# A change to a kernel

A Trainium2 kernel in raw Bass. Each change is traced through the code before it is run; then its result is given, and at the end why.

## The inputs

From the reference program:

~~~python
kernel_name = 'mk_gnn_resnorm_d1_gnn_r8_62d724'
~~~

The reference program's inputs, by name, type and shape:

~~~text
x: float32 [8192, 256]
src: int32 [131072]
dst: int32 [131072]
edge_attr_64: float32 [131072, 64]
L0_gnn_w_e: float32 [64, 256]
L0_gnn_b_e: float32 [256]
L0_gnn_w1: float32 [256, 256]
L0_gnn_b1: float32 [256]
L0_gnn_w2: float32 [256, 256]
L0_gnn_b2: float32 [256]
L0_gnn_bn1_g: float32 [256]
L0_gnn_bn1_b: float32 [256]
L0_gnn_in_w: float32 [768, 256]
L0_gnn_in_b: float32 [768]
L0_gnn_out_w: float32 [256, 256]
L0_gnn_out_b: float32 [256]
L0_gnn_bn2_g: float32 [256]
L0_gnn_bn2_b: float32 [256]
L0_gnn_m_w1: float32 [256, 512]
L0_gnn_m_b1: float32 [512]
L0_gnn_m_w2: float32 [512, 256]
L0_gnn_m_b2: float32 [256]
L0_gnn_bn3_g: float32 [256]
L0_gnn_bn3_b: float32 [256]
~~~

## The kernel

This version passes the check below. Parts that the changes do not touch are left out, as marked.

~~~python
from contextlib import ExitStack
import concourse.bass as bass
from concourse import mybir
fp32 = mybir.dt.float32
f32r = mybir.dt.float32r
i32 = mybir.dt.int32
ALU = mybir.AluOpType
ACT = mybir.ActivationFunctionType
AX = mybir.AxisListType
N, C, E, ED = 8192, 256, 131072, 64
H, NPG = 4, 32
DH = C // H
CC = C // 128
P = 128
TG = 8
GE = TG * P
NG = E // GE
PG = TG // 2
# ... lines 19 to 25 stand in the diff
AHEAD = 3
XB = 8
XB_ROWS = N // XB // P
XB_PAIR = 2 * XB * PG + 16
SLACK = 2
BN_SCALE = 1.0 / (1.0 + 1e-5) ** 0.5
LN_EPS = 1e-5
PER = N // NG
# ... lines 34 to 45 stand in the diff
    k = Kept()
    k.t, k.out = t, out
    k.sum_dram = nc.dram_tensor("sum_dram", (N, C), fp32, kind="Internal").ap()
    k.oT_dram = nc.dram_tensor("oT_dram", (IT, P, CC, NB), fp32, kind="Internal").ap()
    k.xb_dram = nc.dram_tensor("xb_dram", (N, C), fp32, kind="Internal").ap()
    with ExitStack() as ctx:
        def sb(name, shape, dt=fp32):
            return ctx.enter_context(nc.sbuf_tensor(name, shape, dt))
        k.bank = [ctx.enter_context(nc.psum_tensor(f"bank{n}", [P, 512], fp32)) for n in range(6)]
        k.EA, k.G = k.bank[0:3], k.bank[3:5]
        k.both = ctx.enter_context(nc.psum_tensor("both", [P, 1024], fp32))
        k.X = [k.both[:, 0:512], k.bank[5], k.both[:, 512:1024]]
        k.aggT = sb("aggT", [P, CC, N])
        k.ident, k.iota = sb("ident", [P, P]), sb("iota", [P, P])
        k.even, k.eps = sb("even", [P, 1]), sb("eps", [P, 1])
        k.vecT = sb("vecT", [P, NV])
        k.s12 = sb("s12", [P, 8])
        k.c0, k.c3, k.mb1 = sb("c0", [P, CC]), sb("c3", [P, CC]), sb("mb1", [P, 4])
# ... lines 64 to 71 left out
        k.iwT, k.owT = sb("iwT", [P, CC, 3 * C]), sb("owT", [P, CC, C])
        k.w1, k.w2 = sb("w1", [P, CC, C]), sb("w2", [P, CC, C])
        k.m1, k.m2 = sb("m1", [P, CC, 2 * C]), sb("m2", [P, 4, C])
# ... lines 75 to 79 left out
        k.xT = sb("xT", [P, 3, CC, NB])
        k.qT, k.kT = sb("qT", [P, CC, NB]), sb("kT", [P, CC, NB])
        k.vn = sb("vn", [P, 2, C])
        k.dif, k.ex = sb("dif", [P, 2 * H, NPG]), sb("ex", [P, 2 * H, NPG])
        k.prob, k.probT = sb("prob", [P, 2 * H, NPG]), sb("probT", [P, 2 * H, P])
        k.mx, k.sm, k.rs = sb("mx", [P, 2 * H]), sb("sm", [P, 2 * H]), sb("rs", [P, 2 * H])
        k.oT = sb("oT", [P, 2, CC, NB])
        k.h1, k.o, k.z = sb("h1", [P, CC, NB]), sb("o", [P, CC, NB]), sb("z", [P, CC, NB])
        k.h2 = sb("h2", [P, 4, NB])
# ... lines 89 to 97 left out
def program(nc, k):
    t, EA, G, X = k.t, k.EA, k.G, k.X
    aggT, ident, vecT, s12 = k.aggT, k.ident, k.vecT, k.s12
    xg, ea, mh, ml, onehot = k.xg, k.ea, k.mh, k.ml, k.onehot
    with ExitStack() as ctx:
# ... lines 103 to 106 left out
        s_we, s_vec, s_in, s_ow, s_w1, s_w2, s_m1, s_m2, s_gam = (
            sem(f"s_{n}_loaded") for n in ("we", "vectors", "in_w", "out_w", "w1", "w2",
# ... lines 109 to 111 left out
        s_xadd, s_xbst = sem("s_be_added"), [sem(f"s_xb_stored_{n}") for n in range(2)]
# ... lines 113 to 116 left out
        s_bias = sem("s_biases_made")
        s_ea = [sem(f"s_edge_attr_{n}") for n in range(NEA)]
        s_xg = [sem(f"s_gathered_{n}") for n in range(NX)]
        s_seedv = sem("s_x_b_e_seeded")
        s_seed, s_prod, s_mh, s_ml = (sem(n) for n in ("s_x_seeded", "s_ea_product", "s_msg_high",
                                                       "s_msg_low"))
        s_hot, s_seg, s_agg, s_aggT, s_added = (sem(n) for n in (
            "s_onehot", "s_pair_summed", "s_agg_copied", "s_agg_transposed", "s_agg_added"))
        s_pre = [sem(f"s_agg_preloaded_{n}") for n in range(2)]
        s_xT = [sem(f"s_xT_loaded_{n}") for n in range(3)]
        s_q, s_qc, s_kk, s_kc, s_v, s_vc = (sem(n) for n in (
            "s_q", "s_q_copied", "s_k", "s_k_copied", "s_v", "s_v_copied"))
        s_sc, s_dif, s_exp, s_prob, s_soft = (sem(n) for n in (
            "s_scores", "s_scores_shifted", "s_exp", "s_probs", "s_softmax_chain"))
        s_av, s_oc = sem("s_attention_out"), sem("s_attention_out_copied")
        s_ost = [sem(f"s_oT_stored_{n}") for n in range(2)]
        s_p1, s_h1, s_p2, s_o, s_z = (sem(n) for n in ("s_w1_product", "s_h1", "s_w2_product",
                                                       "s_out_made", "s_z"))
        s_p3, s_h2, s_p4 = sem("s_m1_product"), sem("s_h2"), sem("s_m2_product")
        s_xn = [sem(f"s_x_rows_{n}") for n in range(2)]
        s_r, s_st, s_mv, s_log, s_root, s_rs, s_y = (sem(n) for n in (
# ... lines 138 to 145 left out
        def _(sp):
            def load_ea(n):
                if n >= NEA:
                    sp.wait_ge(s_prod, 2 * (n - NEA) + 2)
                sp.dma_start(ea[:, n % NEA, :], t["ea"][n, :, :]).then_inc(s_ea[n % NEA], 16)
            def load_xT(i):
                if i >= 3:
                    sp.wait_ge(s_o, i - 2)
                    sp.wait_ge(s_v, i - 2)
                sp.dma_start(k.xT[:, i % 3, :, :], t["xT"][i, :, :, :]).then_inc(s_xT[i % 3], 16)
            def preload(i):
                if i >= 2:
                    sp.wait_ge(s_pre[i % 2], 16 * (i // 2))
                sp.dma_start(aggT[:, :, i * NB:(i + 1) * NB],
                             t["xT"][i, :, :, :]).then_inc(s_pre[i % 2], 16)
            sp.dma_start(k.srcs[:, 0:8 * TG], t["srcs"][:, 0:8 * TG]).then_inc(s_src, 16)
            sp.dma_start(k.dst_g[:, :], t["dst_g"]).then_inc(s_dstg, 16)
            load_ea(0)
            sp.dma_start(k.dst_p[:, :, :], t["dst_p"]).then_inc(s_dstp, 16)
            sp.dma_start(k.srcs[:, 8 * TG:], t["srcs"][:, 8 * TG:]).then_inc(s_src2, 16)
            load_ea(1)
            load_xT(0)
            for i in range(AHEAD):
# ... lines 169 to 171 left out
            def load_part(m):
                if m >= 2:
                    sp.wait_ge(s_xbst[m % 2], 16 * (m // 2))
# ... lines 175 to 208 stand in the diff
            def stored():
                for n in range(2):
                    sp.wait_ge(s_out[n], 16 * (IT // 2))
                    sp.wait_ge(s_ost[n], 16 * (IT // 2))
# ... lines 213 to 218 left out
        def _(pool):
            nc.gpsimd.memset(ident[:, :], 0.0).then_inc(s_ident, 1)
            pool.wait_ge(s_ident, 1)
            nc.gpsimd.affine_select(out=ident[:, :], in_=ident[:, :], compare_op=ALU.not_equal,
# ... lines 223 to 228 left out
            for q in range(NP):
# ... lines 230 to 233 left out
                if q == XB_PAIR:
                    for n in range(2):
                        pool.wait_ge(s_xbst[n], 16 * (XB // 2))
                if NX <= q < XB_PAIR + NX:
                    pool.wait_ge(s_seedv, q - NX + 1)
                if q >= XB_PAIR + NX:
                    pool.wait_ge(s_seed, q - NX + 1 - XB_PAIR)
                for n in range(2):
                    at = 2 * q + n
# ... lines 243 to 251 left out
        def _(act):
# ... lines 253 to 255 left out
            act.dma_start(vecT[:, :], t["vec"]).then_inc(s_vec, 16)
            act.dma_start(k.iwT[:, :, :], t["in_w"]).then_inc(s_in, 16)
            act.dma_start(k.gammas[:, :, :], t["gammas"]).then_inc(s_gam, 16)
            act.dma_start(k.owT[:, :, :], t["out_w"]).then_inc(s_ow, 16)
            act.dma_start(k.w1[:, :, :], t["w1"]).then_inc(s_w1, 16)
            act.dma_start(k.w2[:, :, :], t["w2"]).then_inc(s_w2, 16)
            act.dma_start(k.m1[:, :, :], t["m1"]).then_inc(s_m1, 16)
# ... lines 263 to 269 stand in the diff
                nc.scalar.activation(mh[:, q % 4, :], EA[q % 3][:, :], ACT.Relu
                                     ).then_inc(s_mh, 1)
            def copy_agg(n):
                act.wait_ge(s_seg, 4 * n + 4)
                nc.scalar.copy(k.agg[:, :], G[n % 2][:, 0:C]).then_inc(s_agg, 1)
            def biased(to, of, bias, func):
                for c in range(CC):
# ... lines 277 to 350 stand in the diff
        @block.vector
        def _(dve):
# ... lines 353 to 358 left out
            def seed(q):
                dve.wait_ge(s_xg[q % NX], 32 * (q // NX + 1))
                if q < 3:
                    dve.wait_ge(s_set, 1)
                else:
                    dve.wait_ge(s_ml, q - 2)
                nc.vector.tensor_tensor(
                    EA[q % 3][:, :].rearrange("p (t c) -> p t c", c=C),
                    k.be_rows[:, :].unsqueeze(1).to_broadcast([P, 2, C]),
                    xg[:, q % NX, :].rearrange("p (t c) -> p t c", c=C), ALU.add
                ).then_inc(s_seedv, 1)
# ... lines 370 to 393 left out
            nc.vector.tensor_scalar(bad, bad, float(-PER * SLACK), None, ALU.is_lt)
            step_of(nc.vector.tensor_scalar(off, off, float(AHEAD * NB - (GI - 1) * PER - P), None,
# ... lines 396 to 402 left out
            step_of(nc.vector.tensor_tensor(
                k.rel[:, :, :], k.dst_p[:, :, :],
                X[0][:, 0:P].unsqueeze(2).to_broadcast([P, NG, TG]), ALU.subtract))
            nc.vector.tensor_copy(k.base_i[:, :], X[0][:, 0:P])
# ... lines 407 to 414 stand in the diff
                    dve.wait_ge(s_m2, 16)
                    for n, (w, blocks) in enumerate(((k.w2, CC), (k.owT, CC), (k.m2, 4))):
                        ins = nc.vector.scalar_tensor_tensor(
                            w[:, :, :], w[:, :, :], BN_SCALE,
                            k.gammas[:, n:n + 1, :].to_broadcast([P, blocks, C]),
                            ALU.mult, ALU.mult)
                    ins.then_inc(s_scaled, 1)
                    dve.wait_ge(s_vec, 16)
                    for n, v in enumerate((V_G1, V_G2, V_G3)):
# ... lines 424 to 430 stand in the diff
                                            ALU.mult)
                    nc.vector.tensor_tensor(k.fold[:, :], s12[:, 2:4], vecT[:, V_OB:V_OB + 2],
                                            ALU.mult)
                    step_of(nc.vector.tensor_tensor(k.c3[:, :], vecT[:, V_A1:V_A1 + 2],
                                                    vecT[:, V_A2:V_A2 + 2], ALU.add))
                    settle()
# ... lines 437 to 443 stand in the diff
                                            ).then_inc(s_c0, 1)
                    dve.wait_ge(s_c0, 1)
                    step_of(nc.vector.tensor_tensor(k.c3[:, :], k.c0[:, :],
                                                    vecT[:, V_MB2:V_MB2 + 2], ALU.add))
                    settle()
                    step_of(nc.vector.tensor_tensor(k.c3[:, :], k.c3[:, :], s12[:, 4:6], ALU.mult))
# ... lines 450 to 456 stand in the diff
            def low(q):
                dve.wait_ge(s_mh, q + 1)
                nc.vector.scalar_tensor_tensor(ml[:, q % 4, :], EA[q % 3][:, :], 0.0,
                                               mh[:, q % 4, :].bitcast(fp32), ALU.max,
                                               ALU.subtract).then_inc(s_ml, 1)
            def add_be(n):
                m, half = n // 2, n % 2
                dve.wait_ge(s_xrow[m % 2], 16 * (m // 2 + 1))
                part = k.xrow[:, m % 2, :, half * P:(half + 1) * P]
                nc.vector.tensor_tensor(
                    part, G[half][:, 3 * P:4 * P].unsqueeze(1).to_broadcast([P, XB_ROWS, P]), part,
                    ALU.add).then_inc(s_xadd, 1)
            def make_onehot(n):
                nc.vector.tensor_tensor(
# ... lines 471 to 481 stand in the diff
                        dve.wait_ge(s_pre[m], 16)
                block = n // GI + AHEAD - 1
                if n % GI == 0 and block < IT:
                    dve.wait_ge(s_pre[block % 2], 16 * (block // 2 + 1))
                window = aggT[:, :, bass.ds(at, P)]
# ... lines 487 to 496 stand in the diff
                    ins.then_inc(s_soft, 1)
                    dve.wait_ge(s_soft, 4 * i + 1)
                    for g in quarter:
                        ins = nc.vector.tensor_tensor(
# ... lines 501 to 507 stand in the diff
                    nc.vector.reciprocal(k.rs[:, :], k.sm[:, :]).then_inc(s_soft, 1)
                    dve.wait_ge(s_soft, 4 * i + 3)
                    nc.vector.tensor_tensor(k.prob[:, :, :], k.ex[:, :, :],
                                            k.rs[:, :].unsqueeze(2).to_broadcast([P, 2 * H, NPG]),
                                            ALU.mult).then_inc(s_soft, 1)
                    dve.wait_ge(s_soft, 4 * i + 4)
                    for g in quarter:
# ... lines 515 to 540 stand in the diff
                    ins.then_inc(s_st, 1)
                    dve.wait_ge(s_st, j + 1)
# ... lines 543 to 552 stand in the diff
                    nc.vector.scalar_tensor_tensor(k.fix[:, :], var, LN_EPS, k.fix[:, :],
                                                   ALU.add, ALU.mult).then_inc(s_rs, 1)
                    dve.wait_ge(s_rs, 3 * j + 2)
                    nc.vector.scalar_tensor_tensor(k.rstd[:, :], k.fix[:, :], 1.5, k.root[:, :],
                                                   ALU.add, ALU.mult).then_inc(s_rs, 1)
# ... lines 558 to 560 left out
                    for b in range(2):
                        ins = nc.vector.tensor_scalar(k.y[:, j % 2, b, :], k.r[:, b, :],
# ... lines 563 to 589 stand in the diff
                general_vector(nc, k, g, dve)
        @block.tensor
        def _(pe):
            def product(to, blocks, stationary, moving, start=True, stop=True):
                for c in range(blocks):
                    ins = nc.tensor.matmul(to, stationary(c), moving(c),
                                           start=start and c == 0, stop=stop and c == blocks - 1)
                return ins
            pe.wait_ge(s_ident, 2)
            for b in EA:
                for n in range(4):
                    ins = nc.tensor.matmul(b[:, n * P:(n + 1) * P], ident[:, :], ident[:, :],
# ... lines 602 to 604 left out
            nc.tensor.transpose(X[0][:, 0:P], k.lohi[:, 2:3].to_broadcast([P, P]), ident[:, :])
            nc.tensor.transpose(X[0][:, P:2 * P], k.lohi[:, 3:4].to_broadcast([P, P]), ident[:, :]
                                ).then_inc(s_baseT, 1)
# ... lines 608 to 615 stand in the diff
                    pe.wait_ge(s_seed, 2 * d + 2 - XB_PAIR)
                for two in range(2):
                    for pair in range(2):
                        rows = slice(pair * ED, (pair + 1) * ED)
                        at = (2 * h + two) * P
                        ins = nc.tensor.matmul(EA[(2 * d + pair) % 3][:, two * C:(two + 1) * C],
                                               ea[rows, n % NEA, at:at + P], k.we[rows, :],
                                               start=False, stop=True,
                                               skip_group_check=True)
# ... lines 625 to 631 stand in the diff
                                               half[:, q % 4, two * C:(two + 1) * C],
                                               start=j == 0 and two == 0 and half is mh,
# ... lines 634 to 646 stand in the diff
                        ins = product(X[2][:, b:b + 1], CC,
# ... lines 648 to 654 stand in the diff
                        ins = product(X[2][:, 4 + b:5 + b], CC,
# ... lines 656 to 687 stand in the diff
                            at, c = DH * (h % 2), h // 2
                            col = (2 * b + c) * P
                            ins = nc.tensor.matmul(X[2 * (h % 2)][:, col:col + P],
# ... lines 691 to 698 stand in the diff
                            ins = nc.tensor.matmul(X[1][at:at + DH, col:col + P],
                                                   k.vn[:, b, h * DH:(h + 1) * DH],
                                                   k.probT[:, H * (h % 2) + 2 * b + h // 2, :],
# ... lines 702 to 771 stand in the diff
class General:
    TILES, BLOCKS = E // P, N // P
    def __init__(self, sem):
# ... lines 775 to 780 left out
        self.turn, self.block, self.blockT, self.placed, self.wl = (sem(n) for n in (
            "s_general_turn", "s_block_loaded", "s_block_transposed", "s_block_placed",
            "s_we_rows"))
        self.nl, self.p1, self.h1, self.p2, self.o, self.z = (sem(n) for n in (
            "s_g_loaded", "s_g_w1", "s_g_h1", "s_g_w2", "s_g_out", "s_g_z"))
        self.p3, self.h2, self.p4, self.norm, self.y, self.out = (sem(n) for n in (
# ... lines 787 to 796 left out
        b.dst_f, b.to_f, b.earlier = (rows[:, 4, n:n + 1] for n in range(3))
        b.src_i, b.dst_i, b.to_i = (k.dst_g[:, n:n + 1] for n in range(3))
        return b
def general_sync(nc, k, g, sp):
# ... lines 801 to 810 left out
        for to, of in ((b.src_i, t["src"]), (b.dst_i, t["dst"])):
# ... lines 812 to 831 left out
    sp.wait_ge(g.out, 16 * IT + 16)
def general_pool(nc, k, g, pool):
# ... lines 834 to 840 left out
    with pool.Fori(0, g.TILES) as n:
        pool.wait_ge(g.load, 48 * n + 48)
        pool.sem_inc(g.turn, 1)
# ... lines 844 to 848 left out
        pool.sem_inc(g.turn, 1)
# ... lines 850 to 854 left out
def general_scalar(nc, k, g, act):
    b, X = General.buffers(k), k.X
# ... lines 857 to 859 left out
    with act.Fori(0, IT) as j:
# ... lines 861 to 864 left out
        ins.then_inc(g.h1, 1)
# ... lines 866 to 874 left out
        ins.then_inc(g.h2, 1)
# ... lines 876 to 879 left out
        nc.scalar.activation(k.root[:, :], k.logv[:, :], ACT.Exp, scale=-0.5).then_inc(g.root, 1)
def general_vector(nc, k, g, dve):
    b, X, bank = General.buffers(k), k.X, k.bank
# ... lines 883 to 886 left out
    with dve.Fori(0, g.TILES) as n:
        dve.wait_ge(g.load, 48 * n + 48)
        dve.sem_inc(g.turn, 1)
# ... lines 890 to 895 left out
        nc.vector.tensor_tensor(b.same_low, b.same, b.below, ALU.mult).then_inc(g.chain, 1)
        dve.wait_ge(g.chain, 4 * n + 2)
        nc.vector.tensor_reduce(b.earlier, b.same_low, AX.X, ALU.max).then_inc(g.chain, 1)
# ... lines 899 to 905 left out
        nc.vector.tensor_tensor(b.msg, bank[2][:, 0:C], b.rows_x, ALU.add).then_inc(g.msg, 1)
# ... lines 907 to 910 left out
        nc.vector.tensor_tensor(b.rows_s, bank[3][:, 0:C], b.rows_s, ALU.add).then_inc(g.new, 1)
# ... lines 912 to 918 left out
    with dve.Fori(0, IT) as j:
        dve.wait_ge(g.p2, j + 1)
        dve.sem_inc(g.turn, 1)
# ... lines 922 to 931 left out
        dve.sem_inc(g.turn, 1)
# ... lines 933 to 936 left out
        dve.sem_inc(g.turn, 1)
# ... lines 938 to 942 left out
        nc.vector.scalar_tensor_tensor(k.fix[:, :], k.root[:, :], -0.5, k.root[:, :], ALU.mult,
                                       ALU.mult).then_inc(g.norm, 1)
# ... lines 945 to 948 left out
        nc.vector.scalar_tensor_tensor(k.rstd[:, :], k.fix[:, :], 1.5, k.root[:, :], ALU.add,
                                       ALU.mult).then_inc(g.norm, 1)
# ... lines 951 to 955 left out
def general_tensor(nc, k, g, pe):
    b, X, bank, ident = General.buffers(k), k.X, k.bank, k.ident
    pe.wait_ge(g.we, 32)
    pe.wait_ge(g.wl, 2)
    with pe.Fori(0, g.TILES) as n:
        pe.wait_ge(g.dst, n + 1)
        nc.tensor.transpose(bank[1][:, 0:P], b.dst_f.to_broadcast([P, P]), ident[:, :])
        nc.tensor.transpose(bank[0][0:ED, 0:P], b.feat, ident[:, :]).then_inc(g.T, 1)
# ... lines 964 to 975 left out
    def product(to, blocks, stationary, moving, start=True, stop=True):
        for c in range(blocks):
            ins = nc.tensor.matmul(to, stationary(c), moving(c), start=start and c == 0,
                                   stop=stop and c == blocks - 1)
        return ins
    pe.wait_ge(g.placed, g.BLOCKS + 1)
    with pe.Fori(0, IT) as j:
        pe.wait_ge(g.nl, 48 * j + 48)
        pe.sem_inc(g.turn, 1)
# ... lines 985 to 989 left out
        pe.wait_ge(g.h1, j + 1)
        pe.sem_inc(g.turn, 1)
        for n in range(CC):
            to = X[1][:, n * NB:(n + 1) * NB]
# ... lines 994 to 999 left out
        pe.sem_inc(g.turn, 1)
# ... lines 1001 to 1004 left out
        pe.wait_ge(g.h2, j + 1)
        pe.wait_ge(g.z, j + 1)
        pe.sem_inc(g.turn, 1)
        for n in range(2):
            row = slice(n * P, (n + 1) * P)
            to = X[2][:, n * C:(n + 1) * C]
# ... lines 1011 to 1053 left out
~~~

## The check

Each version is built for the chip and then run in the instruction-level simulator with its race detector on. The run must end, and the outputs must be finite and agree with the reference within bounds. A version can fail by a data race, a semaphore race, a deadlock, NaN or inf, wrong values, a read of memory that it has not written, or a refusal by the build. The simulator fills memory that was never written with NaN and refuses most reads of bytes that still belong to an earlier tile.

## Change 1, to the kernel above

~~~diff
--- before.py
+++ after.py
@@ -19,7 +19,8 @@
 NP = NG * PG
 IT = 32
 GI = NG // IT
-PI = GI * PG
+TI = GI * PG // 2
+ND = NP // 2
 NB = N // IT
 NX = 8
 NEA = 3
@@ -34,12 +35,14 @@
 V_INB, V_B1, V_B2, V_G1, V_A1, V_OB, V_G2, V_A2, V_MB1, V_MB2, V_G3, V_A3 = (
     0, 6, 8, 10, 12, 14, 16, 18, 20, 24, 26, 28)
 NV = 30
-NODE_STEPS = 20
-LAST_START = 4 * (NG - 1) + 11
-NODE_START = [PI * (j + 2) for j in range(IT - 1)] + [LAST_START]
-SLOTS = LAST_START + NODE_STEPS
-def nodes_in(slot):
-    return [(j, slot - at) for j, at in enumerate(NODE_START) if 0 <= slot - at < NODE_STEPS]
+NODE_TURNS = 13
+LAST_START = ND + 2
+NODE_START = [TI * (j + 2) + 1 for j in range(IT - 1)] + [LAST_START]
+TURNS = LAST_START + NODE_TURNS
+def nodes_in(turn):
+    return [(j, turn - at) for j, at in enumerate(NODE_START) if 0 <= turn - at < NODE_TURNS]
+def heads_in(turn):
+    return [(i, turn - TI * i) for i in range(IT) if 0 <= turn - TI * i < 2 * TI]
 class Kept:
     pass
 def gnn_layer(nc, t, out):
@@ -175,34 +178,35 @@
                 sp.dma_start(k.xrow[:, m % 2, :, :], x_parts[m, :, :, :]).then_inc(s_xrow[m % 2], 16)
             for m in range(2):
                 load_part(m)
-            for slot in range(SLOTS):
-                i, p = slot // PI, slot % PI
-                if slot % PG == 2 and slot // PG + 2 < NG:
-                    load_ea(slot // PG + 2)
-                m = slot // (2 * PG)
-                if slot % (2 * PG) == 7 and m < XB:
+            for turn in range(TURNS):
+                i, p = turn // TI, turn % TI
+                if turn % 2 == 1 and turn // 2 + 2 < NG:
+                    load_ea(turn // 2 + 2)
+                m = turn // 4
+                if turn % 4 == 3 and m < XB:
                     sp.wait_ge(s_xadd, 2 * m + 2)
                     sp.dma_start(xb_parts[m, :, :, :], k.xrow[:, m % 2, :, :]
                                  ).then_inc(s_xbst[m % 2], 16)
-                if slot % (2 * PG) == 2 and 2 <= m + 1 < XB:
+                if turn % 4 == 1 and 2 <= m + 1 < XB:
                     load_part(m + 1)
-                if p == 3 and 1 <= i <= IT:
-                    sp.wait_ge(s_oc, i)
-                    sp.dma_start(k.oT_dram[i - 1, :, :, :], k.oT[:, (i - 1) % 2, :, :]
-                                 ).then_inc(s_ost[(i - 1) % 2], 16)
-                if p == 6 and i + AHEAD < IT:
+                if p == 3 and i + AHEAD < IT:
                     preload(i + AHEAD)
-                if p == 12 and i + 1 < IT:
+                if p == 5 and i + 1 < IT:
                     load_xT(i + 1)
-                for j, step in nodes_in(slot):
-                    if step == 5:
+                for h, step in heads_in(turn):
+                    if step == 12:
+                        sp.wait_ge(s_oc, h + 1)
+                        sp.dma_start(k.oT_dram[h, :, :, :], k.oT[:, h % 2, :, :]
+                                     ).then_inc(s_ost[h % 2], 16)
+                for j, step in nodes_in(turn):
+                    if step == 4:
                         if j == 0:
                             sp.wait_ge(s_scaled, 1)
                         if j >= 2:
                             sp.wait_ge(s_r, j - 1)
                         sp.dma_start(k.xn[:, j % 2, :, :], x_blocks[j, :, :, :]
                                      ).then_inc(s_xn[j % 2], 16)
-                    if step == 19:
+                    if step == 12:
                         sp.wait_ge(s_y, j + 1)
                         sp.dma_start(out_blocks[j, :, :, :], k.y[:, j % 2, :, :]
                                      ).then_inc(s_out[j % 2], 16)
@@ -263,7 +267,7 @@
             act.dma_start(k.m2[:, :, :], t["m2"]).then_inc(s_m2, 16)
             def seed(q):
                 act.wait_ge(s_xg[q % NX], 32 * (q // NX + 1))
-                act.wait_ge(s_ml, q - 2)
+                act.wait_ge(s_ml, q - 2 if q % 2 == 0 else q - 1)
                 nc.scalar.copy(EA[q % 3][:, :], xg[:, q % NX, :]).then_inc(s_seed, 1)
             def high(q):
                 act.wait_ge(s_prod, q // 2 + 1)
@@ -277,74 +281,92 @@
                     ins = nc.scalar.activation(to[:, c, :], of[:, c * NB:(c + 1) * NB], func,
                                                bias=bias[:, c:c + 1])
                 return ins
-            def attention(i, p):
-                if p == 3:
-                    act.wait_ge(s_q, i + 1)
-                    biased(k.qT, X[1], vecT[:, V_INB:V_INB + 2], ACT.Identity).then_inc(s_qc, 1)
-                if p == 7:
-                    act.wait_ge(s_kk, i + 1)
-                    biased(k.kT, X[0], vecT[:, V_INB + 2:V_INB + 4], ACT.Identity
-                           ).then_inc(s_kc, 1)
-                if p == 12:
+            def early_attention(i, step):
+                if step == 5:
+                    if i == 0:
+                        act.wait_ge(s_vec, 16)
+                    biased(k.kT, X[0], vecT[:, V_INB + 2:V_INB + 4], ACT.Identity)
+                    biased(k.qT, X[2], vecT[:, V_INB:V_INB + 2], ACT.Identity)
+                if step == 10:
+                    if i == IT - 1:
+                        act.wait_ge(s_v, i + 1)
                     nc.scalar.copy(k.vn[:, :, :].rearrange("p b c -> p (b c)"), X[0][:, :]
                                    ).then_inc(s_vc, 1)
-                if p == 10:
-                    act.wait_ge(s_dif, i + 1)
-                    nc.scalar.activation(k.ex[:, :, :], k.dif[:, :, :], ACT.Exp,
-                                         scale=DH ** -0.5).then_inc(s_exp, 1)
-                if p == 14:
+                if step == 12:
                     if i == IT - 1:
                         act.wait_ge(s_av, i + 1)
                     if i >= 2:
                         act.wait_ge(s_ost[i % 2], 16 * (i // 2))
                     nc.scalar.copy(k.oT[:, i % 2, :, :].rearrange("p c n -> p (c n)"), X[1][:, :]
                                    ).then_inc(s_oc, 1)
-            def node(j, step):
-                A, B, D = X if j < IT - 1 else EA
+            def late_attention(i, step):
                 if step == 1:
-                    act.wait_ge(s_p1, j + 1)
-                    if j == IT - 1:
-                        act.wait_ge(s_p2, j)
+                    act.wait_ge(s_xT[i % 3], 16 * (i // 3 + 1))
+                if step == 7:
+                    act.wait_ge(s_dif, i + 1)
+                    nc.scalar.activation(k.ex[:, :, :], k.dif[:, :, :], ACT.Exp,
+                                         scale=DH ** -0.5).then_inc(s_exp, 1)
+            def early_node(j, step):
+                A, B, L, M, D = (X[1], X[1], X[1], X[2], X[2]) if j < IT - 1 else (
+                    EA[0], EA[1], EA[2], EA[0], EA[1])
+                if step == 1:
+                    if j >= IT - 2:
+                        act.wait_ge(s_p1, j + 1)
                     biased(k.h1, A, vecT[:, V_B1:V_B1 + 2], ACT.Relu).then_inc(s_h1, 1)
-                if step == 6:
+                if step in (7, 8):
+                    half = step - 7
+                    if j >= IT - 2:
+                        act.wait_ge(s_p3, 2 * j + half + 1)
+                    biased(k.h2[:, 2 * half:2 * half + 2, :], (L, M)[half],
+                           k.mb1[:, 2 * half:2 * half + 2], ACT.Relu).then_inc(s_h2, 1)
+            def late_node(j, step):
+                if step == 5:
                     act.wait_ge(s_o, j + 1)
                     if j == 0:
                         act.wait_ge(s_bias, 1)
-                    if j == IT - 1:
+                    if j >= IT - 2:
                         act.wait_ge(s_p4, j)
                     for c in range(CC):
                         ins = nc.scalar.activation(k.z[:, c, :], k.o[:, c, :], ACT.Identity,
                                                    bias=k.c3[:, c:c + 1], scale=s12[:, 4 + c:5 + c])
                     ins.then_inc(s_z, 1)
-                if step in (8, 10):
-                    half = step // 2 - 4
+                if step == 11:
+                    act.wait_ge(s_mv, j + 1)
                     if j >= IT - 2:
-                        act.wait_ge(s_p3, 2 * j + half + 1)
-                    biased(k.h2[:, 2 * half:2 * half + 2, :], B,
-                           k.mb1[:, 2 * half:2 * half + 2], ACT.Relu).then_inc(s_h2, 1)
-                if step == 17:
-                    act.wait_ge(s_mv, j + 1)
-                    if j == IT - 1:
                         act.wait_ge(s_rs, 3 * j)
                     nc.scalar.activation(k.logv[:, :], k.mv[:, :, 1], ACT.Ln, bias=k.eps[:, 0:1]
                                          ).then_inc(s_log, 1)
                     act.wait_ge(s_log, j + 1)
                     nc.scalar.activation(k.root[:, :], k.logv[:, :], ACT.Exp, scale=-0.5
                                          ).then_inc(s_root, 1)
-            for slot in range(SLOTS):
-                i, p = slot // PI, slot % PI
-                if slot % 2 == 0 and XB_PAIR <= slot < NP:
-                    seed(slot)
-                if 2 <= slot < NP + 2:
-                    high(slot - 2)
-                if slot % 2 == 1 and XB_PAIR <= slot < NP:
-                    seed(slot)
-                if slot % PG == 3 and 1 <= slot // PG <= NG:
-                    copy_agg(slot // PG - 1)
-                if i < IT:
-                    attention(i, p)
-                for j, step in nodes_in(slot):
-                    node(j, step)
+            def early(turn):
+                if turn % 2 == 0 and 2 <= turn <= 2 * NG:
+                    copy_agg(turn // 2 - 1)
+                for i, step in heads_in(turn):
+                    early_attention(i, step)
+                for j, step in nodes_in(turn):
+                    early_node(j, step)
+            for turn in range(TURNS):
+                a, b = 2 * turn, 2 * turn + 1
+                if XB_PAIR <= a + 2 < NP:
+                    seed(a + 2)
+                if a < NP:
+                    high(a)
+                if a + 2 < XB_PAIR:
+                    early(turn)
+                if b < NP:
+                    high(b)
+                if a + 2 >= XB_PAIR:
+                    early(turn)
+                if XB_PAIR <= b + 2 < NP:
+                    seed(b + 2)
+                n = turn // 2 + 1
+                if turn % 2 == 0 and 2 <= n < NG:
+                    act.wait_ge(s_ea[n % NEA], 16 * (n // NEA + 1))
+                for i, step in heads_in(turn):
+                    late_attention(i, step)
+                for j, step in nodes_in(turn):
+                    late_node(j, step)
             with act.If(act.value_load(k.bad_i[0:1, 0:1], min_val=0, max_val=1) > 0):
                 act.wait_ge(s_go, 1)
                 general_scalar(nc, k, g, act)
@@ -407,8 +429,8 @@
             step_of(nc.vector.tensor_reduce(span, X[0][:, P:2 * P], AX.X, ALU.max))
             settle()
             nc.vector.tensor_copy(k.bad_i[:, :], span)
-            def weights(slot):
-                if slot == 3:
+            def weights(turn):
+                if turn == 1:
                     dve.wait_ge(s_gam, 16)
                     dve.wait_ge(s_ow, 16)
                     dve.wait_ge(s_w2, 16)
@@ -424,7 +446,7 @@
                         ins = nc.vector.tensor_scalar(s12[:, 2 * n:2 * n + 2], vecT[:, v:v + 2],
                                                       BN_SCALE, None, ALU.mult)
                     step_of(ins)
-                if slot == 4:
+                if turn == 2:
                     settle()
                     nc.vector.tensor_tensor(s12[:, 6:8], s12[:, 0:2], s12[:, 2:4], ALU.add)
                     nc.vector.tensor_tensor(k.c0[:, :], s12[:, 0:2], vecT[:, V_B2:V_B2 + 2],
@@ -437,7 +459,6 @@
                     step_of(nc.vector.tensor_tensor(k.c0[:, :], k.c0[:, :], k.fold[:, :], ALU.add))
                     settle()
                     step_of(nc.vector.tensor_tensor(k.c0[:, :], k.c0[:, :], k.c3[:, :], ALU.add))
-                if slot == 5:
                     settle()
                     dve.wait_ge(s_fold, 1)
                     nc.vector.tensor_tensor(k.c0[:, :], k.c0[:, :], X[2][:, 0:2], ALU.add
@@ -450,7 +471,7 @@
                     settle()
                     nc.vector.tensor_tensor(k.c3[:, :], k.c3[:, :], vecT[:, V_A3:V_A3 + 2],
                                             ALU.add)
-                if slot == 6:
+                if turn == 3:
                     dve.wait_ge(s_mc, 1)
                     nc.vector.tensor_tensor(k.mb1[:, :], X[2][:, 4:8], vecT[:, V_MB1:V_MB1 + 4],
                                             ALU.add).then_inc(s_bias, 1)
@@ -471,11 +492,11 @@
                     onehot[:, n % 2, :, :],
                     G[n % 2][:, 2 * P:3 * P].unsqueeze(1).to_broadcast([P, TG, P]),
                     k.rel[:, n, :].unsqueeze(2).to_broadcast([P, TG, P]),
-                    ALU.is_equal).then_inc(s_hot, 1)
+                    ALU.is_equal)
             def add_agg(n):
                 at = nc.vector.value_load(k.base_i[0:1, n:n + 1], min_val=0, max_val=N - P)
                 dve.wait_ge(s_aggT, n + 1)
-                if n >= NG - 2:
+                if n == NG - 1:
                     dve.wait_ge(s_added, n)
                 if n == 0:
                     for m in range(AHEAD - 1):
@@ -487,10 +508,10 @@
                 nc.vector.tensor_tensor(window,
                                         G[n % 2][:, 0:C].rearrange("p (c n) -> p c n", n=P),
                                         window, ALU.add).then_inc(s_added, 1)
-            def attention(i, p):
+            def attention(i, step):
                 quarter = [slice(n * NPG, (n + 1) * NPG) for n in range(P // NPG)]
                 scores = k.both[:, :].rearrange("p (h n) -> p h n", n=P)
-                if p == 9:
+                if step == 6:
                     dve.wait_ge(s_sc, i + 1)
                     for g in quarter:
                         ins = nc.vector.tensor_reduce(k.mx[g, :], scores[g, :, g], AX.X, ALU.max)
@@ -501,7 +522,9 @@
                             k.dif[g, :, :], scores[g, :, g],
                             k.mx[g, :].unsqueeze(2).to_broadcast([NPG, 2 * H, NPG]), ALU.subtract)
                     ins.then_inc(s_dif, 1)
-                if p == 11:
+                if step == 8:
+                    if i == IT - 1:
+                        dve.wait_ge(s_exp, i + 1)
                     nc.vector.tensor_reduce(k.sm[:, :], k.ex[:, :, :], AX.X, ALU.add
                                             ).then_inc(s_soft, 1)
                     dve.wait_ge(s_soft, 4 * i + 2)
@@ -515,26 +538,26 @@
                         ins = nc.vector.transpose(k.probT[g, :, g], k.prob[g, :, :])
                     ins.then_inc(s_prob, 1)
             def node(j, step):
-                A, B, D = X if j < IT - 1 else EA
-                if step == 5:
+                B, D = (X[1], X[2]) if j < IT - 1 else (EA[1], EA[1])
+                if step == 4:
                     dve.wait_ge(s_p2, j + 1)
-                    if j == IT - 1:
+                    if j >= IT - 2:
                         dve.wait_ge(s_p3, 2 * j)
                         dve.wait_ge(s_z, j)
                     for c in range(CC):
                         ins = nc.vector.scalar_tensor_tensor(
                             k.o[:, c, :], k.xT[:, j % 3, c, :], s12[:, 6 + c:7 + c],
-                            D[:, c * NB:(c + 1) * NB], ALU.mult, ALU.add)
+                            B[:, c * NB:(c + 1) * NB], ALU.mult, ALU.add)
                     ins.then_inc(s_o, 1)
-                if step == 15:
+                if step == 9:
                     dve.wait_ge(s_p4, j + 1)
                     dve.wait_ge(s_xn[j % 2], 16 * (j // 2 + 1))
-                    if j == IT - 1:
+                    if j >= IT - 2:
                         dve.wait_ge(s_y, j)
                     nc.vector.tensor_tensor(k.r[:, :, :].rearrange("p b c -> p (b c)"), D[:, :],
                                             k.xn[:, j % 2, :, :].rearrange("p b c -> p (b c)"),
                                             ALU.add).then_inc(s_r, 1)
-                if step == 16:
+                if step == 10:
                     dve.wait_ge(s_r, j + 1)
                     for b in range(2):
                         ins = nc.vector.bn_stats(k.stats[:, b, :], k.r[:, b, :])
@@ -543,10 +566,9 @@
                     for b in range(2):
                         ins = nc.vector.bn_aggr(k.mv[:, b, :], k.stats[:, b, :])
                     ins.then_inc(s_mv, 1)
-                if step == 18:
+                if step == 11:
                     var = k.mv[:, :, 1]
-                    if j >= IT - 3:
-                        dve.wait_ge(s_root, j + 1)
+                    dve.wait_ge(s_root, j + 1)
                     nc.vector.scalar_tensor_tensor(k.fix[:, :], k.root[:, :], -0.5, k.root[:, :],
                                                    ALU.mult, ALU.mult).then_inc(s_rs, 1)
                     dve.wait_ge(s_rs, 3 * j + 1)
@@ -563,27 +585,30 @@
                                                       k.mv[:, b, 0:1], k.rstd[:, b:b + 1],
                                                       ALU.subtract, ALU.mult)
                     ins.then_inc(s_y, 1)
-            for slot in range(SLOTS):
-                i, p = slot // PI, slot % PI
-                if slot % 2 == 0 and 2 <= slot < XB_PAIR:
-                    seed(slot)
-                if 2 <= slot < NP + 2:
-                    low(slot - 2)
-                if slot % 2 == 1 and 2 <= slot < XB_PAIR:
-                    seed(slot)
-                if slot % PG == 1:
-                    n = slot // PG
-                    if 2 <= n < NG + 2:
-                        add_agg(n - 2)
-                    if n < 2 * XB:
-                        add_be(n)
-                    if n < NG:
-                        make_onehot(n)
-                if i == 0:
-                    weights(slot)
-                if i < IT:
-                    attention(i, p)
-                for j, step in nodes_in(slot):
+            make_onehot(0)
+            for turn in range(TURNS):
+                a, b = 2 * turn, 2 * turn + 1
+                if a + 2 < XB_PAIR:
+                    seed(a + 2)
+                if a < NP:
+                    low(a)
+                if b < NP:
+                    low(b)
+                if b + 2 < XB_PAIR:
+                    seed(b + 2)
+                n = turn // 2
+                if turn % 2 == 0 and n < 2 * XB:
+                    add_be(n)
+                if turn % 2 == 1:
+                    if 1 <= n <= NG:
+                        add_agg(n - 1)
+                    if n + 1 < NG:
+                        make_onehot(n + 1)
+                if turn < TI:
+                    weights(turn)
+                for i, step in heads_in(turn):
+                    attention(i, step)
+                for j, step in nodes_in(turn):
                     node(j, step)
             with dve.If(dve.value_load(k.bad_i[0:1, 0:1], min_val=0, max_val=1) > 0):
                 dve.wait_ge(s_go, 1)
@@ -608,8 +633,8 @@
             pe.wait_ge(s_we, 16)
             def products(d):
                 n, h = d // 2, d % 2
-                if h == 0:
-                    pe.wait_ge(s_ea[n % NEA], 16 * (n // NEA + 1))
+                if h == 0 and n < 2:
+                    pe.wait_ge(s_ea[n], 16)
                 if 2 * d < XB_PAIR:
                     pe.wait_ge(s_seedv, 2 * d + 2)
                 else:
@@ -625,7 +650,8 @@
                 ins.then_inc(s_prod, 1)
             def sum_pair(q):
                 n, j = q // PG, q % PG
-                pe.wait_ge(s_ml, q + 1)
+                if q >= NP - 2:
+                    pe.wait_ge(s_ml, q + 1)
                 for two in range(2):
                     for half in (mh, ml):
                         ins = nc.tensor.matmul(G[n % 2][:, 0:C], onehot[:, n % 2, 2 * j + two, :],
@@ -634,13 +660,14 @@
                                                stop=j == PG - 1 and two == 1 and half is ml)
                 ins.then_inc(s_seg, 1)
             def transpose_agg(n):
-                pe.wait_ge(s_agg, n + 1)
+                if n == NG - 1:
+                    pe.wait_ge(s_agg, n + 1)
                 for c in range(CC):
                     ins = nc.tensor.transpose(G[n % 2][:, c * P:(c + 1) * P],
                                               k.agg[:, c * P:(c + 1) * P], ident[:, :])
                 ins.then_inc(s_aggT, 1)
-            def weights(slot):
-                if slot == 4:
+            def weights(turn):
+                if turn == 2:
                     pe.wait_ge(s_scaled, 1)
                     pe.wait_ge(s_vec, 16)
                     for b in range(CC):
@@ -648,7 +675,7 @@
                                       lambda c: k.owT[:, c, b * P:(b + 1) * P],
                                       lambda c: vecT[:, V_INB + 4 + c:V_INB + 5 + c])
                     ins.then_inc(s_fold, 1)
-                if slot == 6:
+                if turn == 3:
                     pe.wait_ge(s_c0, 1)
                     pe.wait_ge(s_m1, 16)
                     for b in range(4):
@@ -656,32 +683,18 @@
                                       lambda c: k.m1[:, c, b * P:(b + 1) * P],
                                       lambda c: k.c0[:, c:c + 1])
                     ins.then_inc(s_mc, 1)
-            def attention(i, p):
+            def attention(i, step):
                 xT = k.xT[:, i % 3, :, :]
-                if p in (1, 2, 5, 6):
-                    n, b = p // 4, (p - 1) % 2
-                    if p == 1:
-                        pe.wait_ge(s_xT[i % 3], 16 * (i // 3 + 1))
-                        if i == 0:
+                if step in (3, 4):
+                    for n, b in ((1, 0),) if step == 3 else ((1, 1), (0, 0), (0, 1)):
+                        if i == 0 and step == 3:
                             pe.wait_ge(s_in, 16)
-                    o = n * C + b * P
-                    ins = product((X[1], X[0])[n][:, b * NB:(b + 1) * NB], CC,
-                                  lambda c: k.iwT[:, c, o:o + P], lambda c: xT[:, c, :])
-                    if b == 1:
-                        ins.then_inc((s_q, s_kk)[n], 1)
-                if p in (10, 11):
-                    b = p - 10
-                    if b == 0:
-                        pe.wait_ge(s_dif, i + 1)
-                    ins = product(X[0][:, b * C:(b + 1) * C], CC,
-                                  lambda c: xT[:, c, b * P:(b + 1) * P],
-                                  lambda c: k.iwT[:, c, 2 * C:3 * C])
-                    if b == 1:
-                        ins.then_inc(s_v, 1)
-                if p == 8:
-                    pe.wait_ge(s_kc, i + 1)
-                    if i == 0:
-                        pe.wait_ge(s_bias, 1)
+                        if i == 0 and n == 0 and b == 0:
+                            pe.wait_ge(s_bias, 1)
+                        o = n * C + b * P
+                        product((X[2], X[0])[n][:, b * NB:(b + 1) * NB], CC,
+                                lambda c: k.iwT[:, c, o:o + P], lambda c: xT[:, c, :])
+                if step == 6:
                     for b in range(2):
                         row = slice(b * P, (b + 1) * P)
                         for h in range(H):
@@ -691,8 +704,20 @@
                                                    k.qT[at:at + DH, c, row], k.kT[at:at + DH, c, row],
                                                    start=True, stop=True)
                     ins.then_inc(s_sc, 1)
-                if p == 13:
-                    pe.wait_ge(s_vc, i + 1)
+                if step in (8, 9):
+                    b = step - 8
+                    if i == IT - 1 and b == 0:
+                        pe.wait_ge(s_dif, i + 1)
+                    ins = product(X[0][:, b * C:(b + 1) * C], CC,
+                                  lambda c: xT[:, c, b * P:(b + 1) * P],
+                                  lambda c: k.iwT[:, c, 2 * C:3 * C])
+                    if b == 1:
+                        ins.then_inc(s_v, 1)
+                if step == 11:
+                    if i == IT - 1:
+                        pe.wait_ge(s_prob, i + 1)
+                        pe.wait_ge(s_h1, i)
+                        pe.wait_ge(s_vc, i + 1)
                     for b in range(2):
                         for h in range(H):
                             at, col = DH * (h % 2), h // 2 * NB + b * P
@@ -702,70 +727,69 @@
                                                    start=True, stop=True)
                     ins.then_inc(s_av, 1)
             def node(j, step):
-                A, B, D = X if j < IT - 1 else EA
+                A, B, L, M, D = (X[1], X[1], X[1], X[2], X[2]) if j < IT - 1 else (
+                    EA[0], EA[1], EA[2], EA[0], EA[1])
                 if step == 0:
                     if j == 0:
                         pe.wait_ge(s_w1, 16)
-                    if j == IT - 1:
-                        pe.wait_ge(s_added, NG)
-                        pe.wait_ge(s_ml, NP)
+                    if j >= IT - 2:
+                        pe.wait_ge(s_added, min(GI * (j + 1) + SLACK, NG))
+                        pe.wait_ge(s_h2, 2 * (IT - 2))
                     for b in range(CC):
                         ins = product(A[:, b * NB:(b + 1) * NB], CC,
                                       lambda c: k.w1[:, c, b * P:(b + 1) * P],
                                       lambda c: aggT[:, c, j * NB:(j + 1) * NB])
                     ins.then_inc(s_p1, 1)
-                if step in (3, 4):
-                    b = step - 3
-                    if b == 0 and j >= IT - 2:
+                if step == 4:
+                    if j >= IT - 2:
                         pe.wait_ge(s_h1, j + 1)
-                        pe.wait_ge(s_oc, j + 1)
-                    to = D[:, b * NB:(b + 1) * NB]
-                    product(to, CC, lambda c: k.owT[:, c, b * P:(b + 1) * P],
-                            lambda c: k.oT[:, j % 2, c, :], stop=False)
-                    ins = product(to, CC, lambda c: k.w2[:, c, b * P:(b + 1) * P],
-                                  lambda c: k.h1[:, c, :], start=False)
-                    if b == 1:
-                        ins.then_inc(s_p2, 1)
-                if step in (7, 9):
-                    half = step // 2 - 3
-                    if half == 0 and j >= IT - 2:
+                        pe.wait_ge(s_oc, IT)
+                    for b in range(CC):
+                        to = B[:, b * NB:(b + 1) * NB]
+                        product(to, CC, lambda c: k.owT[:, c, b * P:(b + 1) * P],
+                                lambda c: k.oT[:, j % 2, c, :], stop=False)
+                        ins = product(to, CC, lambda c: k.w2[:, c, b * P:(b + 1) * P],
+                                      lambda c: k.h1[:, c, :], start=False)
+                    ins.then_inc(s_p2, 1)
+                if step in (6, 7):
+                    half = step - 6
+                    if j >= IT - 2 and half == 0:
                         pe.wait_ge(s_o, j + 1)
-                        pe.wait_ge(s_oc, IT)
-                    if half == 1:
-                        pe.wait_ge(s_h2, 2 * j + 1)
+                    if j >= IT - 2 and half == 1:
+                        pe.wait_ge(s_r, IT - 2)
+                        pe.wait_ge(s_dif, IT)
                     for b in range(2):
                         col = (2 * half + b) * P
-                        ins = product(B[:, b * NB:(b + 1) * NB], CC,
+                        ins = product((L, M)[half][:, b * NB:(b + 1) * NB], CC,
                                       lambda c: k.m1[:, c, col:col + P], lambda c: k.o[:, c, :])
                     ins.then_inc(s_p3, 1)
-                if step in (12, 14):
-                    b = step // 2 - 6
-                    if b == 0:
-                        if j >= IT - 2:
-                            pe.wait_ge(s_h2, 2 * j + 2)
-                            pe.wait_ge(s_z, j + 1)
-                    row = slice(b * P, (b + 1) * P)
-                    to = D[:, b * C:(b + 1) * C]
-                    product(to, 4, lambda c: k.h2[:, c, row], lambda c: k.m2[:, c, :], stop=False)
-                    for c in range(CC):
-                        ins = nc.tensor.matmul(to[:, c * P:(c + 1) * P], k.z[:, c, row],
-                                               ident[:, :], start=False, stop=c == CC - 1)
-                    if b == 1:
-                        ins.then_inc(s_p4, 1)
-            for slot in range(SLOTS):
-                i, p = slot // PI, slot % PI
-                if 3 <= slot < NP + 3:
-                    sum_pair(slot - 3)
-                if slot % PG == 0 and 2 <= slot // PG < NG + 2:
-                    transpose_agg(slot // PG - 2)
-                if i == 0:
-                    weights(slot)
-                if i < IT:
-                    attention(i, p)
-                for j, step in nodes_in(slot):
+                if step == 9:
+                    if j >= IT - 2:
+                        pe.wait_ge(s_z, j + 1)
+                        pe.wait_ge(s_h2, 2 * j + 2)
+                    for b in range(2):
+                        row = slice(b * P, (b + 1) * P)
+                        to = D[:, b * C:(b + 1) * C]
+                        product(to, 4, lambda c: k.h2[:, c, row], lambda c: k.m2[:, c, :],
+                                stop=False)
+                        for c in range(CC):
+                            ins = nc.tensor.matmul(to[:, c * P:(c + 1) * P], k.z[:, c, row],
+                                                   ident[:, :], start=False, stop=c == CC - 1)
+                    ins.then_inc(s_p4, 1)
+            for turn in range(TURNS):
+                if turn < ND:
+                    products(turn)
+                if 1 <= turn <= ND:
+                    sum_pair(2 * turn - 2)
+                    sum_pair(2 * turn - 1)
+                if turn % 2 == 1 and 3 <= turn <= 2 * NG + 1:
+                    transpose_agg(turn // 2 - 1)
+                if turn < TI:
+                    weights(turn)
+                for i, step in heads_in(turn):
+                    attention(i, step)
+                for j, step in nodes_in(turn):
                     node(j, step)
-                if slot % 2 == 1 and slot < NP:
-                    products(slot // 2)
             with pe.If(pe.value_load(k.bad_i[0:1, 0:1], min_val=0, max_val=1) > 0):
                 pe.wait_ge(s_go, 1)
                 general_tensor(nc, k, g, pe)
~~~

### Trace

1. The hunks in order.
 - Constants: `PI` (slots) becomes `TI = GI*PG//2`, `ND = NP//2`. With GE=1024, NG=128, PG=4, NP=512, IT=32, GI=4: TI=8, ND=256, NB=256, XB_PAIR=80, LAST_START=258, TURNS=271.
 - `NODE_START` is 8(j+2)+1, with 13 steps; `heads_in` gives steps 0..15.
 - Sync: loads and stores retimed by turn.
 - Scalar: seed's wait on `s_ml`; attention and node split into early and late; q and k copies from X[2] and X[0] lose their increments and waits; an `s_ea` wait is added.
 - Vector: weights by turn; `make_onehot` loses `s_hot`; `add_agg`, attention and node retimed.
 - Tensor: many waits made conditional on the last blocks; banks change from A,B,D to A,B,L,M,D.

2. Edge products. PE turn d calls `products(d)`, which waits on seeds 2d and 2d+1, then `sum_pair(2d-2)` and `sum_pair(2d-1)`. Scalar turn d: seed(2d+2), high(2d), high(2d+1), seed(2d+3). Vector: low(2d), low(2d+1). For even q, seed q waits `s_ml >= q-2`, so low(q-3) is done, which is the previous user of EA[q%3]. For odd q it waits q-1, so low(q-2) is done. Products(d+1) writes EA[(2d+2)%3] and EA[(2d+3)%3] after seeds. Pair 2d+3 shares its bank with 2d; seed(2d+3) waits for ml 2d+2, hence low(2d+1). This closes.

3. `sum_pair(q)` without its `s_ml` wait for q < NP-2. At PE turn t it reads mh and ml of 2t-2, 2t-1. Products(t) just before waited for the seed of 2t+1. Scalar seed(2t+1) waited `s_ml >= 2t`, so low(2t-1) is done. In the vector range, seed(2t+1) is issued after low(2t-1) on the same queue and its increment follows in order. At t=39, 2d=78 < 80 uses seedv 80; at t=40, `s_seed >= 2`, meaning seed(80), seed(81), the latter with `s_ml >= 80`. At t=256, q=510 waits explicitly. Closed.

4. Is onehot ready without `s_hot`? `make_onehot(n+1)` runs at vector turn 2n+1, after low(4n+3). `sum_pair(4n+4)` is at PE turn 2n+3, after products(2n+3), which needs seed(4n+7) and so low(4n+5), issued in vector turn 2n+2, after the onehot. In-order completion on the vector queue carries it. `make_onehot(0)` precedes the loop. It overwrites onehot[(n+1)%2], last read by sums of n-1, pairs up to 4n-1, at PE turn 2n. Vector low(4n+3) needs high(4n+3), which needs `s_prod >= 2n+2`, that is products(2n+1), after the sums of turn 2n in PE order. Closed.

5. G banks. `sum_pair(4n)` starts at turn 2n+1 in G[n%2], whose older user is aggregate n-2: copy_agg(n-2) at scalar turn 2n-2, transpose(n-2) at PE turn 2n-1, add_agg(n-2) at vector turn 2n-1. Before turn 2n+1's sums, products(2n+1) needs seed(4n+3), so low(4n+1), issued in vector turn 2n, after add_agg(n-2). Closed. Onehot's read of G[n%2][:,2P:3P] for index n+1 at vector turn 2n+1 could meet a PE write to the same bank: G[(n+1)%2] is also used by aggregate n-1, transposed at PE turn 2n+1 and added immediately before at vector turn 2n+1, after `s_aggT >= n`. PE's next write there is turn 2n+3, ordered by step 4. `add_be(n)` reads G[n%2] at vector turn 2n, n<16. PE at turn 2n+1 sums into G[n%2]: products(2n+1) needs seed(4n+3), issued vector turn 2n before add_be? In the vector range, `seed(b+2)` at turn a/2=2n is seed(4n+3), placed before `add_be(n)` in that turn.

6. Does PE's `sum_pair(4n)` therefore collide with `add_be(n)`? Vector turn 2n: seed(4n+2), low(4n), low(4n+1), seed(4n+3), then `add_be(n)`, reading `G[half][:, 3*P:4*P]` with half = n%2. PE turn 2n+1: products wait `s_seedv >= 4n+4`, met by seed(4n+3); then `sum_pair(4n)` writes `G[n % 2][:, 0:C]`, a matmul into the same 2 KiB bank and the same quadrants, with no `s_ml` wait. No printed line before it waits for `s_xadd` or anything later than seed(4n+3) on the vector queue. For n=0: seeds 2,3 at vector turn 0, then add_be(0) reads G[0]; PE turn 1 sums pair 0 into G[0].

7. Could another wait cover this? products(1) also waits `s_ea[n]` only for h==0. In products(2n+1), h is 1, so nothing. Products(2n+1) itself writes EA; eight small matmuls of 256 columns, then sum_pair(4n). add_be waits `s_xrow[m%2]`, a DMA semaphore, which can make it still later, and it processes XB_ROWS*P = 8*128 = 1024 fp32 elements with a PSUM input. By the Trainium skill's Vector page, a PSUM fp32 operand runs at one element per cycle, above 1 µs at 0.96 GHz. Four products, each row of 256 columns, take about 0.43 µs or more warm, fp32 perhaps several passes. So overlap is plausible at any rate, and a detector needs only the missing order.

8. Did the older schedule order this? There, vector at slot 4n+1 ran low(4n-1) and seed(4n+1), then add_be(n); sum_pair(4n) at slot 4n+3 waited `s_ml >= 4n+1`, and low(4n) comes at slot 4n+2, after add_be. That removed wait carried the order. After the change even `s_ml` for 4n is issued before add_be, so the wait would not help either. The question is whether the beginning of the transposed step helps: `transpose_agg(n-1)` at turn 2n+1 comes after sum_pair, and its wait applies only for the last. No cover is found.

9. Is bank-sharing with different columns counted? The PSUM page of the Trainium skill says a TensorE write against a VectorE read in one bank and quadrant collides even with disjoint columns. Columns 384..511 and 0..255 are both bank G[0]. Additionally, `start=True` clears only bits, so the base columns' data stay; only the access clash matters.

10. Remaining places. K and q copies: PE step 3/4 products at turn 8i+3/4, scalar step 5 reads X[0], X[2]; high(2(8i+5)) waited for `s_prod` of turn 8i+5, after those products. Scores at PE step 6: products(8i+6) needs seed(16i+13), issued at scalar turn 8i+5 after early when a+2 >= 80. For i=0, turn 5, the seeds are vector ones, but early precedes high(b) there, and low(11) before seed(13) waits on it. That arrangement is evidently deliberate and closes. `weights` turn 3 reads X[2][:,4:8] after `s_mc`; turn-3 attention writes X[0] at step 3, X[2] at step 4 after `s_bias`. Closed.

11. The forecast: a PSUM bank conflict between `add_be(n)` on the vector engine and `sum_pair(4n)` on PE, unordered by any printed line and present from n=0 on. No circular wait and no value fault was found. The main doubt is whether the detector treats disjoint columns of one bank as a conflict.

Verdict before the run: it fails with a data race (chance of passing: 18 in 100).

### Result

The version failed with a data race.

~~~text
PsumBankConflict: PSUM bank conflict (core 0): DVE READ(bank3) and the earlier PE WRITE(bank3) both use PSUM bank 3, partitions 0-31, and nothing orders them: the earlier instruction is PE instruction #30 and engine DVE is only synchronized with PE instructions through #18.
Prior Instruction I-12888 :  PE Matmult out=[dt.float32@bank3_set:[[512, 128], [1, 256]]] in=[dt.float32r@ml_set+768:[[2048, 128], [1, 256]], dt.float32r@onehot_set+384:[[2048, 128], [1, 128]]] start_tensor_calc=False stop_tensor_calc=False tile_size=(128, 128) tile_position=(0, 0)  update:S[s_pair_summed]++1
Current Instruction I-7980 : DVE TensorTensor wait:S[s_x_part_0]>=16 out=[dt.float32@xrow_set:[[4096, 128], [256, 8], [1, 128]]] in=[dt.float32@bank3_set+384:[[512, 128], [0, 8], [1, 128]], dt.float32@xrow_set:[[4096, 128], [256, 8], [1, 128]]] op=AluOpType.add  update:S[s_be_added]++1
~~~

## Trying a fix

Step 6 found this fault. The DVE TensorTensor waiting on s_x_part_0 is `add_be(0)`, reading bank3, G[0], from column 384; PE #30 is a `sum_pair` matmul there, and DVE knows PE only through #18. Placing `add_be(n)` ahead of `seed(b + 2)` lets `s_seedv` order it before `sum_pair(4n)`.

~~~diff
--- before.py
+++ after.py
@@ -595,9 +595,9 @@
                 if b < NP:
                     low(b)
-                if b + 2 < XB_PAIR:
-                    seed(b + 2)
                 n = turn // 2
                 if turn % 2 == 0 and n < 2 * XB:
                     add_be(n)
+                if b + 2 < XB_PAIR:
+                    seed(b + 2)
                 if turn % 2 == 1:
                     if 1 <= n <= NG:
~~~

`products(2n+1)` waits for `s_seedv` 4n+4, now raised after `add_be(n)`, so `sum_pair(4n)` follows the read; all 16 calls fall within the vector seeds. `add_agg(n-2)` still precedes it. The seed now also waits for the `xrow` load, but parts from 2 on are issued three turns earlier, so no circular wait appears. Counts stay unchanged. The main risk is a second unordered bank or buffer that this first stop hid among the many dropped waits. Chance of passing: 82 in 100.

The patched version failed with a data race.

~~~text
PsumBankConflict: PSUM bank conflict (core 0): Activation READ(both) and the earlier PE WRITE(both) both use PSUM bank 7, partitions 0-31, and nothing orders them: the earlier instruction is PE instruction #5183 and engine Activation is only synchronized with PE instructions through #5180. Two engines may not access one 2048-byte PSUM bank within the same 32-partition quadrant at the same time, reads included and whether or not their bytes overlap (here partitions 0-127 on PE and 0-127 on Activation): the bank is one single-ported RAM per partition and the hardware does not arbitrate. On trn2 the NEFF runs to completion and NRT reports TRAINIUM_NC_ERROR_TYPE_PSUM_COLLISION (NRT_EXEC_COMPLETED_WITH_ERR, code 1004), a colliding read can return corrupted data and a colliding Activation or DVE write is mostly dropped; measured for every pairing of a PE write, an Activation read or write and a DVE read or write in one block, clean across quadrants and across banks. Order the two with a semaphore wait, or put them on different banks. (neuron-cc's scheduler fences such pairs, in a pass conc
~~~

### A second try, on top of the first

The first conflict is gone; another it hid shows. By recount, PE #5180 ends `sum_pair(511)`; #5183 opens block 29's half 1 product into X[2], bank 7, at turn 256. Scalar reads it at turn 257 in `early_node` step 8. The change starts block 29 at 249, so no `high` remains, and `j >= IT - 2` skips its `s_p3` wait. `IT - 3` includes it. The message is cut before its instruction lines. The same tail has another fault: `LAST_START` 258 is one turn after block 30's 257. Block 31 overwrites `h1` before block 30's product reads it, and `z` at 263 waits for `s_p4` 31, which needs `h2` from scalar turns 264 and 265. A gap of four restores buffer order; more waits could not break that circle.

~~~diff
--- before.py
+++ after.py
@@ -37,5 +37,5 @@
 NV = 30
 NODE_TURNS = 13
-LAST_START = ND + 2
+LAST_START = ND + 5
 NODE_START = [TI * (j + 2) + 1 for j in range(IT - 1)] + [LAST_START]
 TURNS = LAST_START + NODE_TURNS
@@ -316,5 +316,5 @@
                 if step in (7, 8):
                     half = step - 7
-                    if j >= IT - 2:
+                    if j >= IT - 3:
                         act.wait_ge(s_p3, 2 * j + half + 1)
                     biased(k.h2[:, 2 * half:2 * half + 2, :], (L, M)[half],
~~~

`s_p3` 60 comes from PE turn 256, before its `s_h2` 60 wait at 257, so the read is ordered without a circle. With block 31 at 261, its `s_p1` follows block 30's `s_p2`, and `z` is issued at 266, after block 30's `h2`. Counts stay; TURNS becomes 274. The risk is a store or wait in left-out lines, or another dropped wait near the last seeds. Chance of passing: 80 in 100.

The patched version passed the check.

The pass confirms both orders together; the patched version was not run on a chip. It cures the two reported conflicts. No run tested `LAST_START` alone: its fault rests on the recount, and its cure is shown only by the whole passing. The patch gives up `seed(b + 2)` ahead of `add_be(n)`, and three turns of overlap between the last block and block 30. The changed condition also makes half 0 of block 29 wait, which `copy_agg(127)` already covered.

## Why change 1 failed

Two engines in one PSUM bank and quadrant must be ordered, even at disjoint columns; the message and the Trainium skill's PSUM page state this. Before the change `sum_pair(4n)` waited for `low(4n)`, issued after `add_be(n)`.

The second fault has the same rule: an order borrowed from the pair pipeline ends with the pairs. Before, block 29's half 1 was read at slot 506, where `high(504)` had waited for `s_prod` 253, raised in slot 505 after that product.

For a single buffer, the previous block's last use has to be ordered before the next block's write. Block 31 used to start seven slots after block 30, past its `s_p2`.

That page measures wrong reads and error 1004, so on a chip either read could return wrong data, with that error, when the two overlap; this was not run on a chip.

The trace in hindsight. The forecast of a data race was right, and step 6 decided it. The message shows pair 1, the second sum of the same turn, where step 6 named pair 0.

Step 7 is false in "eight small matmuls of 256 columns": `products` loops two by two and issues four.

Step 10 accepts the attention order partly because it is "evidently deliberate", which is a guess, though its counts hold. It does not follow the node blocks past the last pair, where the second conflict lay.

The result settles the doubt of steps 9 and 11: disjoint columns of one bank do count as a conflict.

Step 11's "No circular wait and no value fault was found" missed the tail. Step 1 had computed 258 for the last start, but did not set it beside block 30's start at 257. By the recount, the scalar engine waits there for `s_p4` at 31 before it makes the `h2` that this count needs. No run showed this deadlock, since the conflicts stopped the earlier ones.

To carry over. When a rescheduling moves a PSUM read behind the increment that releases another engine, or drops a wait, check that some remaining wait still orders the read against another engine's writes into the same quadrants of that bank, whichever columns each uses. Check the last turns apart, where the pipeline that lent the order has ended and the last blocks start closer together.
